# A change to a kernel

A Trainium2 kernel in Tile for eight cores. Each change is traced through the code before it is run; then its result is given, and at the end why.

## The inputs

From the reference program:

~~~python
kernel_name = 'mk_decoder_postln_d1_seqx_r8_6c7853'
~~~

The reference program's inputs, by name, type and shape, before any split over the cores:

~~~text
x: bfloat16 [32, 64, 256]
ctx_512: bfloat16 [32, 64, 64]
L0_attn_Wq: bfloat16 [256, 256]
L0_attn_bq: bfloat16 [256]
L0_attn_Wk: bfloat16 [256, 256]
L0_attn_bk: bfloat16 [256]
L0_attn_Wv: bfloat16 [256, 256]
L0_attn_bv: bfloat16 [256]
L0_attn_Wo: bfloat16 [256, 256]
L0_attn_bo: bfloat16 [256]
L0_attn_alibi_slopes: bfloat16 [16]
L0_ffn_gate_w: bfloat16 [64, 256]
L0_ffn_w_gate_up: bfloat16 [64, 352, 256]
L0_ffn_w_down: bfloat16 [64, 256, 176]
L0_ffn_ws_gate_up: bfloat16 [704, 256]
L0_ffn_ws_down: bfloat16 [256, 352]
~~~

## The kernel

This version passes the check below. Parts that the changes do not touch are left out, as marked.

~~~python
import numpy as np
import concourse.bass as bass
from concourse import mybir
from concourse.kernels.custom_comms import mesh
BF = mybir.dt.bfloat16
F16 = mybir.dt.float16
F32 = mybir.dt.float32
ALU = mybir.AluOpType
AF = mybir.ActivationFunctionType
AX = mybir.AxisListType
C = 64
CAP = 64
HC = 48
ORDER = ("a1 a2 b1 a3 b2 w4 a4 b3 k a5 b4 a6 b5 w3 a7 a8 b6 a9 w5 a10 b7 a11 w4 b8 a12 z b9 a13 w2 b10 a14 b11 a15 "
         "b12 w1 b13 a16 a17 b14 a18 b15 w2 b16 a19 b17 w3 a20 w3 b18 a21 v w2 b19 b20 a22 b21 s a23 b22 a24 u w2 "
         "b23 P b24 t R Q S")
W = dict(x=6, w=1, s=3, v=8, k=0)
NEG = -30000.0
def input_shard_spec():
    ax = ("core_a", "core_b", "hbm")
    return {
        "x": (ax, None, None),
        "ctx_512": (ax, None, None),
        "L0_ffn_w_gate_up": (ax, None, None),
        "L0_ffn_w_down": (ax, None, None),
    }
def bc(ap, axis, n):
    u = ap.unsqueeze(axis)
    shape = list(u.shape)
    shape[axis] = n
    return u.broadcast_to(shape)
def np_bf16(a):
    import ml_dtypes
    return np.asarray(a, dtype=np.float32).astype(ml_dtypes.bfloat16)
def kernel(tc, ins, outs):
    nc = tc.nc
    G = [list(range(8))]
    V, S, PL, PE = nc.vector, nc.scalar, nc.gpsimd, nc.tensor
    p = np.arange(128)
    ident_np = np.eye(128)
    tri_np = (p[:, None] < p[None, :]).astype(np.float32)
    causal_np = np.where((p[:, None] % 64) >= np.arange(64)[None, :], 0.0, NEG).astype(np.float16)
    kmask_np = (p[:, None] // 8 % 4 == np.arange(4)[None, :]).astype(np.float32)
    pos = np.tile(np.arange(64), 4)
    posr_np = np.zeros((128, 256))
    posr_np[0], posr_np[1], posr_np[2] = 1.0, pos, -pos
    aug = np.zeros((128, 2, 4, 4, 32), np.float32)
    aug[2, 0, :, :, 17] = 1.0
    aug[1, 1, :, :, 16] = 1.0
    import ml_dtypes
    words = np.concatenate([
        np_bf16(ident_np).view(np.uint16), np_bf16(tri_np).view(np.uint16), causal_np.view(np.uint16),
        np_bf16(posr_np).view(np.uint16), kmask_np.view(np.uint16).reshape(128, 8)], 1)
    ctab = nc.inline_tensor(np.ascontiguousarray(words).view(ml_dtypes.bfloat16), name="ctab")
    rtab = nc.inline_tensor(np_bf16(aug.reshape(128, 1024)), name="rtab")
    sel_np = (np.arange(64)[:, None, None] % 32 == np.arange(8)[None, :, None]) * np.ones((64, 8, 64))
    stab = nc.inline_tensor(np_bf16(sel_np.reshape(64, 512)), name="stab")
    with tc.sbuf_pool(name="sb", bufs=1) as sb, tc.sbuf_pool(name="wk", bufs=2) as wk, \
            tc.psum_pool(name="ps", bufs=6) as ps, tc.psum_pool(name="pa", bufs=1) as pa:
        def T(shape, dt, name, tag=None):
            return sb.tile(shape, dt, name=name, tag=tag or name)
        spare_bank = []
        def PS(shape, dt, name):
            if not spare_bank:
                return ps.tile(shape, dt, name=name, tag="ps")
            ap = spare_bank.pop()[0:shape[0]]
            n = int(np.prod(shape[1:]))
            ap = (ap.bitcast(BF) if dt == BF else ap)[:, 0:n]
            if len(shape) == 2:
                return ap
            names = " ".join("abcd"[:len(shape) - 1])
            return ap.rearrange(f"p ({names}) -> p {names}", **dict(zip("abcd", shape[1:])))
        def zero(eng, ap):
            eng.memset(ap, 0.0)
        xflat = ins["x"][:].rearrange("b s d -> (b s) d")
        dum = T([128, 8], F32, "dum")
        augt = T([128, 2, 4, 128], BF, "augt")
        WqP = T([128, 2, 2, 512], BF, "WqP", tag="QT")
        wsrc = T([128, 512], BF, "wsrc")
        V.memset(wsrc[:].bitcast(F32), 1.0)
        V.memset(dum[:], 0.0)
        def warm(n):
            if n:
                out = spare_bank.pop() if spare_bank else ps.tile([128, 512], F32, name="wt", tag="ps")[:]
                for _ in range(n):
                    PE.matmul(out, lhsT=wsrc[:, 0:128], rhs=wsrc[:], start=True, stop=True, skip_group_check=True)
                spare_bank.append(out)
        x_tm = T([128, 2, 256], BF, "x_tm")
        nc.sync.dma_start(out=x_tm[:], in_=xflat.rearrange("(t p) d -> p t d", p=128))
        WT = {n: T([128, 2, 256], BF, n + "T") for n in ("Wq", "Wk", "Wv", "Wo")}
# ... lines 91 to 94 left out
        nc.scalar.dma_start(out=ct[:, 128:584], in_=ctab[:, 128:584])
        ident, tri = ct[:, 0:128], ct[:, 128:256]
        cmt = ct[:, 256:320].bitcast(F16)
        posr = ct[:, 320:576]
        cft = ct[:, 576:584].bitcast(F32)
        nc.scalar.dma_start(out=augt[:].rearrange("p a g c -> p (a g c)"), in_=rtab[:, :])
        S.activation(dum[:, 0:1], dum[:, 1:2], AF.Tanh)
        bia = T([1, 5, 256], BF, "bia")
        slopes = lambda: PL.dma_start(out=bia[:, 4, 0:16], in_=ins["L0_attn_alibi_slopes"][:].rearrange("(o h) -> o h", o=1))
        for i, n in enumerate(("bq", "bk", "bv", "bo")):
            PL.dma_start(out=bia[:, i, :], in_=ins["L0_attn_" + n][:].rearrange("(o c) -> o c", o=1))
            if i == 0:
                slopes()
        ctx_dup = T([128, 4, 64], BF, "ctx_dup")
        cb2 = ins["ctx_512"][:].rearrange("b s d -> s b d")
        PL.dma_start(out=ctx_dup[0:64], in_=cb2)
        PL.dma_start(out=ctx_dup[64:128], in_=cb2)
        sel = T([64, 8, 64], BF, "sel")
        PL.dma_start(out=sel[:], in_=stab[:, :].rearrange("p (h k) -> p h k", h=8))
        gT = T([128, 2, 64], BF, "gT")
        nc.sync.dma_start_transpose(out=gT[:], in_=ins["L0_ffn_gate_w"][:, :])
        wsT = T([128, 2, 704], BF, "wsT")
        nc.sync.dma_start_transpose(out=wsT[:], in_=ins["L0_ffn_ws_gate_up"][:, :])
        wgT = T([128, 2, 2816], BF, "wgT")
        nc.sync.dma_start_transpose(out=wgT[:], in_=ins["L0_ffn_w_gate_up"][:].rearrange("e f h -> (e f) h"))
        wd_flat = ins["L0_ffn_w_down"][:].rearrange("e h f -> (e h f)")
        wd_rows = ins["L0_ffn_w_down"][:].rearrange("e h f -> (e h) f")
        wsd = T([128, 3, 256], BF, "wsd")
        for m, c0 in enumerate((0, 128, 224)):
            nc.sync.dma_start_transpose(out=wsd[:, m:m + 1, :], in_=ins["L0_ffn_ws_down"][:, c0:c0 + 128])
        wd1 = T([128, 1, 2048], BF, "wd1")
        nc.sync.dma_start_transpose(out=wd1[:], in_=wd_rows[:, 0:128])
        wd2e = T([64, 2048], BF, "wd2e")
        wd2o = T([128, 1, 2048], BF, "wd2o")
        nc.sync.dma_start_transpose(out=wd2o[:], in_=wd_rows[:, 48:176])
        engs = mybir.EngineType
        with tc.manual_schedule(engines={engs.PE, engs.Activation, engs.DVE, engs.Pool}):
# ... lines 132 to 146 left out
            SENT = -3.0e38
# ... lines 148 to 152 left out
            cmf = T([128, 64, 16], F16, "cmf")
            S.copy(cmf[:], bc(cmt, 2, 16))
            xTp = PS([128, 2, 256], BF, "xTp")
            for t in range(2):
                for kt in range(2):
                    PE.transpose(xTp[:, kt, t * 128:(t + 1) * 128], x_tm[:, t, kt * 128:(kt + 1) * 128], ident)
            for w, n in enumerate(("Wq", "Wk")):
                for kt in range(2):
# ... lines 161 to 218 left out
            PL.tensor_copy(ctx_bd[64:128, :, :, 8:16], ctx_dup[64:128].rearrange("p b (g d) -> p b g d", g=8))
            pv = PS([128, 4, 128], F32, "pv")
            for b in range(4):
                for h2 in range(2):
                    for kt in range(2):
                        PE.matmul(pv[h2 * 64:h2 * 64 + 64, b, :], lhsT=xT[:, kt, b * 64:(b + 1) * 64],
                                  rhs=WT["Wv"][:, kt, :].rearrange("p (m h c) -> p m h c", m=8, h=2)[:, :, h2, :],
                                  start=(kt == 0), stop=False, skip_group_check=True)
                    PE.matmul(pv[h2 * 64:h2 * 64 + 64, b, :], lhsT=posr[:, 0:64],
                              rhs=bvt[:, 0, :].rearrange("p (m h c) -> p m h c", m=8, h=2)[:, :, h2, :],
                              start=False, stop=True, skip_group_check=True)
            pvv = pv[:].rearrange("p b (m c) -> p b m c", m=8)
            pc = PS([128, 2, 2, 128], BF, "pc")
            for t in range(2):
                for hh in range(2):
                    PE.transpose(pc[:, t, hh, :], ctx_rep[:, t].rearrange("p g r d -> p (g r d)")[:, hh * 128:(hh + 1) * 128], ident)
            ctxT = T([128, 2, 2, 128], BF, "ctxT")
            S.copy(V_bd[0:64, :, :, 0:16], pvv[0:64])
            S.copy(V_bd[64:128, :, :, 16:32], pvv[64:128])
            S.copy(ctxT[:], pc[:])
            warm(W["v"])
            km = T([128, 2, 2, 4, 128], BF, "km")
            def make_km():
                for h in range(4):
                    S.activation(km[:, :, :, h].rearrange("p t h c -> p (t h) c"),
                                 ctxT[:].rearrange("p t h c -> p (t h) c"), AF.Identity, scale=cft[:, h:h + 1])
# ... lines 245 to 252 left out
            x1T = T([128, 2, 256], BF, "x1T")
            r2 = T([128, 2, 256], F32, "r2")
            x2 = T([128, 2, 256], F32, "x2")
            x2b = T([128, 2, 256], BF, "x2b")
            x2l = T([128, 2, 256], BF, "x2l")
            x2c = T([128, 2, 256], BF, "x2c")
            x2T = T([128, 2, 256], BF, "x2T")
            t8 = T([128, 2, 8], F32, "t8")
            nm = T([128, 2], F32, "nm")
            ex = T([128, 2, 64], F32, "ex")
            Z = T([128, 2], F32, "Z")
            rep = T([128, 2, 66], F32, "rep")
            mask = T([128, 2, 64], BF, "mask")
            PL.memset(t8[:, :, :], SENT)
            Qs = [T([128, 128, 8], BF, f"Q{t}") for t in range(2)]
            for t in range(2):
                PL.memset(Qs[t][:].rearrange("p (e c) s -> p e c s", e=2)[:, :, HC - HC * t:CAP - HC * t], 0.0)
            iot = T([128, 2, C, 8], BF, "iot")
            PL.iota(iot[:], pattern=[[0, 2], [1, C], [0, 8]], base=1, channel_multiplier=0, allow_small_or_imprecise_dtypes=True)
            def ln_stats(r, nm_, t):
                st = T([128, 6], F32, f"{nm_}st{t}")
                mv = T([128, 2], F32, f"{nm_}mv{t}")
                ve = T([128, 1], F32, f"{nm_}ve{t}")
                rstd = T([128, 1], F32, f"{nm_}rstd{t}")
                V.bn_stats(st[:], r)
                V.bn_aggr(mv[:], st[:])
                V.tensor_scalar(ve[:], mv[:, 1:2], 1e-5, None, op0=ALU.add)
                PL.tensor_tensor(rstd[:], ve[:], mhalf[:, 0:1], op=ALU.pow)
                return mv, rstd
            def ln_center(r, st, out):
                V.tensor_scalar(out, r, st[0][:, 0:1], None, op0=ALU.subtract)
            def ln_bias(st, nm_, t):
                neg = T([128, 1], F32, f"{nm_}neg{t}")
                nb = T([128, 1], F32, f"{nm_}nb{t}")
                PL.tensor_scalar(neg[:], st[0][:, 0:1], -1.0, None, op0=ALU.mult)
                PL.tensor_tensor(nb[:], neg[:], st[1][:], op=ALU.mult)
                return nb
            jes = lambda ap: ap.rearrange("p (s j e) -> p j e s", s=8, j=4)
            rank = T([128, 2, 4, 2, 8], BF, "rank")
            base = T([128, 64], BF, "base")
            ov0 = T([128, 64], BF, "ov0")
            lo = (0, CAP - HC)
            hold = []
            nmxs = [T([128, 4, 32], BF, f"nmx{t}") for t in range(2)]
            for t in range(2):
                zero(PL, nmxs[t][:].rearrange("p i c -> p (i c)").bitcast(F32))
            def chain(t):
                for h in ((slice(0, 8), slice(8, 16)) if t == 0 else (slice(0, 16),)):
                    V.tensor_tensor(thm[:, t, :, h], th[:, t, :, h], cmf[:, :, h], op=ALU.add)
                V.tensor_tensor(mf[:, t], thm[:, t, 0:32], thm[:, t, 32:64], op=ALU.max)
                V.tensor_tensor(mf[:, t, 0:16], mf[:, t, 0:16], mf[:, t, 16:32], op=ALU.max)
                V.tensor_reduce(mx[:, t], mf[:, t, 0:16].rearrange("p k h -> p h k"), axis=AX.X, op=ALU.max)
                V.tensor_tensor(ths[:, t], thm[:, t], bc(mx[:, t], 1, 64), op=ALU.subtract)
                yield
                S.activation(Pm[:, t], ths[:, t].rearrange("p k h -> p h k"), AF.Exp, scale=30.0)
                yield
                pt = PS([128, 8, 128], BF, "pt")
                for m in range(8):
                    PE.transpose(pt[:, m, :], Pm[:, t, 2 * m:2 * m + 2, :].rearrange("p h k -> p (h k)"), ident)
                PT = wk.tile([128, 8, 128], BF, name="PT", tag="PT")
                S.copy(PT[:, 0:4], pt[:, 0:4])
                V.tensor_copy(PT[:, 4:8], pt[:, 4:8])
                yield
                po = PS([128, 8, 34], F32, "po")
                for m in range(8):
                    for bb in range(2):
                        PE.matmul(po[bb * 64:bb * 64 + 64, m, :], lhsT=PT[:, m, bb * 64:bb * 64 + 64],
                                  rhs=V_bd[:, 2 * t + bb, m, :], start=True, stop=True, skip_group_check=True)
                rs = wk.tile([128, 8, 2], F32, name="rs", tag="rs")
                V.reciprocal(rs[:], po[:, :, 32:34])
                ob = wk.tile([128, 256], BF, name="ob", tag="ob")
                V.tensor_tensor(ob[:].rearrange("p (m h d) -> p m h d", m=8, h=2),
                                po[:, :, 0:32].rearrange("p m (h d) -> p m h d", h=2), bc(rs[:], 3, 16), op=ALU.mult)
                yield
                wo = PS([128, 256], F32, "wo")
# ... lines 328 to 352 left out
                PXT = T([128, 16, 128], BF, f"PXT{t}", tag=f"Y{2 + t}")
                pss = []
                for i in range(4):
                    if t == 0 and i >= 2:
                        pss.append(pa.tile([128, 2, 4, 64], F32, name=f"pss{i}", tag=f"acc{i - 2}"))
# ... lines 358 to 369 left out
                def transpose_probs(hf):
                    if hf == 0:
                        pt = PS([128, 8, 128], BF, "ptx")
                    else:
                        pt = pa.tile([128, 8, 128], BF, name="ptx", tag=f"acc{t}")
                    pts.append(pt)
                    for m in range(8):
                        PE.transpose(pt[:, m, :], Px[:, 16 * hf + 2 * m:16 * hf + 2 * m + 2, :].rearrange("p h k -> p (h k)"), ident)
# ... lines 378 to 410 left out
                rx = wk.tile([128, 16, 2], F32, name="rx", tag="rx")
                V.reciprocal(rx[:], pox[:, :, 16:18])
                xo = wk.tile([128, 256], F32, name="xo", tag="xo")
# ... lines 414 to 426 left out
                x2cT = wk.tile([128, 2, 128], BF, name="x2cT", tag="x2cT")
# ... lines 428 to 448 left out
                if t == 0:
                    pn0 = PS([128, 64], F32, "pn0")
                    PE.matmul(pn0[:], lhsT=onesm[:, :], rhs=mask[:, 0, :], start=True, stop=True)
                    V.tensor_scalar(base[:], pn0[:], float(CAP - HC), float(HC), op0=ALU.max, op1=ALU.min)
                    hold.append(pn0)
                yield
            P = T([128, 2, 4, 2, C, 8], BF, "P")
            def make_p(t, j, rk, c0=None, n=HC):
                c0 = lo[t] if c0 is None else c0
                V.tensor_tensor(P[:, t, j, :, c0:c0 + n], iot[:, :, c0:c0 + n], bc(rk[:, t, j], 2, n), op=ALU.is_equal)
            pgs = {}
            def shared_in(t):
                xp = PS([128, 2, 128], BF, "x2bTp")
                for hh in range(2):
                    PE.transpose(xp[:, hh, :], x2b[:, t, hh * 128:(hh + 1) * 128], ident)
                S.copy(x2T[:, :, t * 128:(t + 1) * 128], xp[:])
            def shared_up(t):
                for m, c0 in enumerate((0, 128, 224)):
                    if t == 0:
                        pgs[m] = PS([128, 2, 256], F32, "pgs")
                    for gu in range(2):
                        for hh in range(2):
                            PE.matmul(pgs[m][:, gu, t * 128:(t + 1) * 128], lhsT=wsT[:, hh, gu * 352 + c0:gu * 352 + c0 + 128],
                                      rhs=x2T[:, hh, t * 128:(t + 1) * 128], start=(hh == 0), stop=(hh == 1))
            chains = [chain(0), chain(1)]
            def step(t):
                next(chains[t], None)
            def zeros():
                zero(PL, wd2o[64:80, 0, :].bitcast(F32))
                nc.sync.dma_start(out=wd2e[:], in_=wd2o[64:128, 0, :])
                zero(PL, wsd[0:32, 2, :].bitcast(F32))
            side = {"k": make_km, "z": zeros, "v": lambda: shared_in(0), "u": lambda: shared_in(1), "s": lambda: shared_up(0), "t": lambda: shared_up(1),
                    "P": lambda: make_p(0, 0, rank), "Q": lambda: make_p(0, 1, rank), "R": lambda: make_p(1, 0, rank), "S": lambda: make_p(1, 1, rank)}
            for c in ORDER.split():
                if c[0] in "ab":
                    step("ab".index(c[0]))
                elif c[0] == "w":
                    warm(int(c[1:]))
                else:
                    side[c]()
            warm(W["k"])
# ... lines 490 to 492 left out
            S.activation(dum[:, 2:3], ex[:, 1, 0:1], AF.Silu)
            em = T([128, 2, 64], F32, "em")
            SS = T([128, 2], F32, "SS")
            den = T([128, 2], F32, "den")
            wgt = T([128, 2, 4, 2, 8], BF, "wgt")
            cnt = T([1, 64], BF, "cnt")
            def count():
                pcn = PS([128, 64], F32, "pcn")
                PE.matmul(pcn[:], lhsT=onesm[:, :], rhs=mask[:, 1, :], start=True, stop=False)
                PE.matmul(pcn[:], lhsT=ident, rhs=base[:], start=False, stop=True)
                V.tensor_scalar(cnt[:], pcn[0:1, :], float(-CAP), 0.0, op0=ALU.add, op1=ALU.max)
                V.tensor_tensor(cnt[:], cnt[:], ov0[0:1, :], op=ALU.add)
            cnts = T([1, 8, 64], BF, "cnts")
            mxc = T([1, 1], F32, "mxc")
            mxi = T([1, 1], mybir.dt.int32, "mxi")
            xsend = [T([128, 8, 2, 128], BF, f"xsend{j}", tag=f"XS{j}") for j in range(4)]
            xrecv = [T([128, 8, 2, 128], BF, f"xrecv{j}", tag=f"A{j}") for j in range(4)]
            ysend = [T([128, 8, 256], BF, f"ysend{j}", tag=f"XS{j}") for j in range(4)]
            yrecv = [T([128, 8, 256], BF, f"yrecv{j}", tag=f"Y{j}") for j in range(4)]
            sact = T([128, 3, 256], BF, "sact")
            QT = T([128, 2, 4, 8, 128], BF, "QT")
            acc = {}
            def send(j, rhs, spare=False, mine=()):
                for hf in range(2):
                    for hh in range(2):
                        if spare and hh == 1:
                            pd = pa.tile([128, 4, 128], F32, name="pd", tag=f"acc{hf}")
                        else:
                            pd = PS([128, 4, 128], F32, "pd")
                        for t in range(2):
                            cols, win = rhs(t, hf)
                            PE.matmul(win(pd[:]), lhsT=x2b[:, t, hh * 128:(hh + 1) * 128], rhs=cols,
                                      start=(t == 0), stop=(t == 1), skip_group_check=True)
                        if (hf, hh) in mine:
                            V.tensor_copy(xsend[j][:, hf * 4:hf * 4 + 4, hh, :], pd[:])
                        else:
                            S.copy(xsend[j][:, hf * 4:hf * 4 + 4, hh, :], pd[:])
                mesh.tile_mesh_alltoall_device(tc, xrecv[j][:].rearrange("p r h c -> p r (h c)"),
                                               xsend[j][:].rearrange("p r h c -> p r (h c)"),
                                               "R p S f -> S p R f", replica_groups=G, stream=f"x{j}")
            def dispatch(j, spare=False, mine=((0, 0),), full=False):
                def rhs(t, hf):
                    c0, n = (0, C) if full else (lo[t], HC)
                    return (P[:, t, j].rearrange("p e c s -> p s e c")[:, hf * 4:hf * 4 + 4, :, c0:c0 + n],
                            lambda pd: pd.rearrange("p s (e c) -> p s e c", e=2)[:, :, :, c0:c0 + n])
                send(j, rhs, spare, mine)
            def shared_act(ms):
                for m in ms:
                    ssil = wk.tile([128, 256], BF, name="ssil", tag="ob")
                    S.activation(ssil[:], pgs[m][:, 0, :], AF.Silu)
                    V.tensor_tensor(sact[:, m, :], pgs[m][:, 1, :], ssil[:], op=ALU.mult)
            def shared_down():
                for t in range(2):
                    acc[t] = pa.tile([128, 256], F32, name=f"acc{t}", tag=f"acc{t}")
                    for m in range(3):
                        PE.matmul(acc[t][:], lhsT=sact[:, m, t * 128:(t + 1) * 128], rhs=wsd[:, m, :], start=(m == 0), stop=False,
                                  skip_group_check=True)
                    for r in (x2b, x2l):
                        PE.matmul(acc[t][:], lhsT=ident, rhs=r[:, t], start=False, stop=False, skip_group_check=True)
            def make_q(j, c0=None, n=HC):
                for t in range(2):
                    c = lo[t] if c0 is None else c0
                    V.tensor_tensor(Qs[t][:].rearrange("p (e c) s -> p e c s", e=2)[:, :, c:c + n], P[:, t, j, :, c:c + n],
                                    bc(wgt[:, t, j], 2, n), op=ALU.mult)
            def make_qt(j):
                for t in range(2):
                    pq = PS([128, 8, 128], BF, "pqt")
                    for R in range(8):
                        PE.transpose(pq[:, R, :], Qs[t][:, :, R], ident)
                    S.copy(QT[:, t, j], pq[:])
            def combine(t, j, last=False):
                for R in range(8):
                    PE.matmul(acc[t][:], lhsT=QT[:, t, j, R, :], rhs=yrecv[j][:, R, :], start=False,
                              stop=(last and R == 7), skip_group_check=True)
            acts = {j: {} for j in range(4)}
            def glu(gu, tag):
                sg = wk.tile(list(gu[0].shape), BF, name="sg", tag="sg")
                a = wk.tile(list(gu[0].shape), BF, name=tag, tag=tag)
                S.activation(sg[:], gu[0][:], AF.Silu)
                V.tensor_tensor(a[:], gu[1][:], sg[:], op=ALU.mult)
                return a
            def up_rem(j):
                gu = []
                for k in range(2):
                    pg = PS([128, 2, 4, C], F32, f"pr{k}")
                    for hh in range(2):
                        for e2 in range(2):
                            for par in range(2):
                                c0 = (2 * j + e2) * 352 + k * 176 + 112
                                PE.matmul(pg[par * 64:par * 64 + 64, e2], lhsT=wgT[:, hh, c0:c0 + 64],
                                          rhs=xrecv[j][:, par::2, hh, e2 * 64:(e2 + 1) * 64],
                                          start=(hh == 0 and e2 == 0), stop=(hh == 1), skip_group_check=True)
                    gu.append(pg)
                acts[j]["r"] = glu(gu, "a2")
            def up_main(j):
                for e2 in range(2):
                    e = 2 * j + e2
                    gu = []
                    for k in range(2):
                        pg = PS([128, 8, C], F32, f"pg{k}")
                        for hh in range(2):
                            PE.matmul(pg[:], lhsT=wgT[:, hh, e * 352 + k * 176:e * 352 + k * 176 + 128],
                                      rhs=xrecv[j][:, :, hh, e2 * 64:(e2 + 1) * 64], start=(hh == 0), stop=(hh == 1))
                        gu.append(pg)
                    acts[j][e2] = glu(gu, f"a1{e2}")
            def down(j):
                banks = {}
                for hf in range(2):
                    for par in range(2):
                        py = banks[hf, par] = PS([128, 2, 256], F32, "py")
                        for k in range(2):
                            for e2 in range(2):
                                e = 2 * j + e2
                                PE.matmul(py[e2 * 64:e2 * 64 + 64, k, :], lhsT=acts[j][e2][:, 4 * hf + 2 * k + par, :],
                                          rhs=wd1[:, 0, e * 256:(e + 1) * 256], start=(k == 0), stop=False, skip_group_check=True)
                for hf in range(2):
                    for k in range(2):
                        for e2 in range(2):
                            for par in range(2):
                                e = 2 * j + e2
                                w2 = wd2e[:, e * 256:(e + 1) * 256] if par == 0 else wd2o[64:128, 0, e * 256:(e + 1) * 256]
                                PE.matmul(banks[hf, par][e2 * 64:e2 * 64 + 64, k, :],
                                          lhsT=acts[j]["r"][par * 64:par * 64 + 64, e2, 2 * hf + k, :], rhs=w2,
                                          start=False, stop=(k == 1), skip_group_check=True)
                    for par in range(2):
                        dst = ysend[j][:, 4 * hf + par:4 * hf + par + 3:2, :]
                        if par == 0:
                            V.tensor_copy(dst, banks[hf, par][:])
                        else:
                            S.copy(dst, banks[hf, par][:])
                mesh.tile_mesh_alltoall_device(tc, yrecv[j][:], ysend[j][:], "R p S f -> S p R f", replica_groups=G, stream=f"y{j}")
            o = outs[0][:].rearrange("b s d -> (b s) d").rearrange("(r t p) d -> t p r d", p=128, t=2)
# ... lines 625 to 627 left out
            def finish(t, cc, sems, split=False):
# ... lines 629 to 634 left out
                xc = wk.tile([128, 256], F32, name="xc", tag="xo")
                ln_center(acc[t][:], (mv, None), xc[:])
                V.reciprocal(std[:], std[:])
                V.tensor_scalar(of[:, t], xc[:], std[:], None, op0=ALU.mult)
                if late_out:
                    S.copy(dum[:, 4:5], of[:, t, 0:1])
                    late_out.pop()()
                for p0, n, sem in sems:
                    inc = cc.remote_dma_broadcast_einops(every[t][p0:p0 + n], of[p0:p0 + n, t], remote_sem=sem,
                                                         repeat="R p f -> S p R f")
                    cc.wait_inc(sem, inc, acquire=[every[t][p0:p0 + n]])
                    if split:
                        nc.sync.dma_start(out=o[t][0:64], in_=every[t][0:64])
                        late_out.append(lambda: nc.scalar.dma_start(out=o[t][64:128], in_=every[t][64:128]))
                    else:
                        (nc.sync if p0 == 0 else nc.scalar).dma_start(out=o[t][p0:p0 + n], in_=every[t][p0:p0 + n])
            eps = T([128, 1], F32, "eps")
            PL.memset(eps[:], 1e-5)
            def output():
                return tc.collective(replica_groups=G, shared_outs=[every[0][:], every[1][:]], sems=3, stream="o")
            for t in range(2):
                PL.tensor_tensor(x2l[:, t], x2[:, t], x2b[:, t], op=ALU.subtract)
            V.tensor_scalar(ov0[:], hold[0][:], float(-HC), 0.0, op0=ALU.add, op1=ALU.max)
            dispatch(0, True)
            make_p(0, 2, rank)
            make_p(1, 2, rank)
            dispatch(1, True)
            make_p(0, 3, rank)
            make_p(1, 3, rank)
            shared_act((0,))
            dispatch(2, True)
            shared_act((1,))
            dispatch(3, True)
            shared_act((2,))
            V.tensor_tensor(em[:], ex[:], mask[:], op=ALU.mult)
            V.tensor_reduce(SS[:], em[:], axis=AX.X, op=ALU.add)
            V.scalar_tensor_tensor(den[:], Z[:], 1e-20, SS[:], op0=ALU.mult, op1=ALU.add)
            V.reciprocal(den[:], den[:])
            for t in range(2):
                V.tensor_scalar(wgt[:, t], jes(em[:, t]), den[:, t:t + 1], None, op0=ALU.mult)
            make_q(0)
            up_rem(0)
            up_main(0)
            shared_down()
            up_rem(1)
            up_main(1)
            make_qt(0)
            make_q(1)
            count()
            mesh.tile_mesh_allgather_device(tc, cnts[:], cnt[:], "R p f -> S p R f", replica_groups=G, stream="n")
            down(0)
            up_rem(2)
            up_main(2)
            make_qt(1)
            make_q(2)
            down(1)
            up_rem(3)
            up_main(3)
            down(2)
            make_qt(2)
            make_q(3)
            V.tensor_reduce(mxc[:], cnts[:].rearrange("p r e -> p (r e)"), axis=AX.X, op=ALU.max)
            V.tensor_copy(mxi[:], mxc[:])
            down(3)
            make_qt(3)
            S.activation(dum[:, 3:4], eps[:], AF.Sqrt)
            with output() as cc:
                for t, sems in ((0, ((0, 128, cc.sems[0]),)), (1, ((0, 64, cc.sems[1]), (64, 64, cc.sems[2])))):
                    for j in range(4):
                        combine(t, j, j == 3)
                    finish(t, cc, sems, t == 0)
            load = nc.values_load(mxi[0:1, 0:1], min_val=0, max_val=256)
            rank2 = T([128, 2, 4, 2, 8], BF, "rank2")
            left = T([128, 2, 4, 2, 8], BF, "left")
            flat = lambda ap: ap.rearrange("p j e s -> p (j e s)")
            def fresh(n, js):
                for j in js:
                    xsend[j] = T([128, 8, 2, 128], BF, f"xs{n}{j}", tag=f"XS{j}")
                    xrecv[j] = T([128, 8, 2, 128], BF, f"xr{n}{j}", tag=f"A{j}")
            def fresh_y(n, j):
                ysend[j] = T([128, 8, 256], BF, f"ys{n}{j}", tag=f"XS{j}")
                yrecv[j] = T([128, 8, 256], BF, f"yr{n}{j}", tag=f"Y{j}")
            def again():
                with output() as cc:
                    for t in range(2):
                        finish(t, cc, ((0, 128, cc.sems[t]),))
            def compact():
                V.tensor_scalar(flat(left[:, 0]), flat(rank[:, 0]), float(-HC), None, op0=ALU.add)
                V.tensor_scalar(flat(rank2[:, 1]), flat(rank[:, 1]), float(CAP), None, op0=ALU.is_gt)
                V.scalar_tensor_tensor(left[:, 1], rank[:, 1], float(-CAP), jes(ov0[:]), op0=ALU.add, op1=ALU.add)
                V.tensor_tensor(flat(left[:, 1]), flat(left[:, 1]), flat(rank2[:, 1]), op=ALU.mult)
                fresh("c", (0,))
                Pc = [P[:, t, 0].rearrange("p a c s -> p (a c) s").rearrange("p (e c) s -> p e c s", e=8) for t in range(2)]
                az, azr = [[P[:, t, 1 + g].rearrange("p a c s -> p (a c s)").rearrange("p (e r c) -> p e r c", e=4, r=8)
                            for g in range(2)] for t in range(2)]
                for t in range(2):
                    PL.memset(P[:, t, 1:3].rearrange("p j a c s -> p (j a c s)"), 0.0)
                es = lambda ap: ap.rearrange("p j e s -> p (j e) s")
                for t in range(2):
                    V.tensor_tensor(Pc[t], bc(iot[:, 0, 0:16], 1, 8), bc(es(left[:, t]), 2, 16), op=ALU.is_equal)
                    V.tensor_tensor(Qs[t][:].rearrange("p (e c) s -> p e c s", e=8), Pc[t], bc(es(wgt[:, t]), 2, 16), op=ALU.mult)
                def rhs(t, hf):
                    return (Pc[t].rearrange("p e c s -> p s e c")[:, hf * 4:hf * 4 + 4],
                            lambda pd: pd.rearrange("p s (e c) -> p s e c", e=8))
                send(0, rhs, False, ((0, 0), (1, 1)))
                make_qt(0)
                xe = lambda hh, e: xrecv[0][:, :, hh, e * 16:(e + 1) * 16]
                for rem, rows, dst in ((0, 128, az), (112, 64, azr)):
                    for g in range(2):
                        gu = []
                        for k in range(2):
                            pg = PS([rows, 4, 8, 16], F32, f"pg{k}")
                            for q in range(4):
                                c0 = (4 * g + q) * 352 + k * 176 + rem
                                for hh in range(2):
                                    PE.matmul(pg[:, q], lhsT=wgT[:, hh, c0:c0 + rows], rhs=xe(hh, 4 * g + q),
                                              start=(hh == 0), stop=(hh == 1))
                            gu.append(pg)
                        sg = wk.tile([128, 4, 8, 16], BF, name="sg", tag="sg")
                        S.activation(sg[0:rows], gu[0][:], AF.Silu)
                        for e2 in range(2):
                            V.tensor_tensor(dst[g][0:rows, e2::2, :, e2 * 16:(e2 + 1) * 16], gu[1][:, e2::2], sg[0:rows, e2::2],
                                            op=ALU.mult)
                fresh_y("c", 0)
                for R2 in range(4):
                    py = PS([128, 2, 256], F32, "py")
                    for k in range(2):
                        R = 2 * R2 + k
                        for a, w in ((az, wd1[:, 0]), (azr, wd2e)):
                            rows = 128 if a is az else 64
                            for e2 in range(2):
                                for j in range(4):
                                    e = 2 * j + e2
                                    PE.matmul(py[32 * j:32 * j + 32, k], lhsT=a[e // 4][0:rows, e % 4, R, :],
                                              rhs=w[:, e * 256:(e + 1) * 256], start=(k == 0 and e2 == 0 and a is az),
                                              stop=(k == 1 and e2 == 1 and a is azr),
                                              tile_position=(0, 32 * j), skip_group_check=True)
                    V.tensor_copy(ysend[0][:, 2 * R2:2 * R2 + 2, :], py[:])
                mesh.tile_mesh_alltoall_device(tc, yrecv[0][:], ysend[0][:], "R p S f -> S p R f", replica_groups=G, stream="y0")
                for t in range(2):
                    combine(t, 0, True)
                again()
            def extra(n):
                V.tensor_scalar(rank2[:].rearrange("p t j e s -> p (t j e s)"), left[:].rearrange("p t j e s -> p (t j e s)"),
                                -float(16 + C * n), None, op0=ALU.add)
                fresh(n, range(4))
                for j in range(4):
                    for t in range(2):
                        make_p(t, j, rank2, 0, C)
                    dispatch(j, full=True)
                for j in range(4):
                    make_q(j, 0, C)
                    make_qt(j)
                    up_rem(j)
                    up_main(j)
                    fresh_y(n, j)
                    down(j)
                for t in range(2):
                    for j in range(4):
                        combine(t, j, j == 3)
                again()
                if 16 + (n + 1) * C < 256 - CAP:
                    with tc.If(load > 16 + (n + 1) * C):
                        extra(n + 1)
            with tc.If(load > 0):
                compact()
                with tc.If(load > 16):
                    extra(0)
~~~

## The check

Each version is built for the chip and then run in the instruction-level simulator with its race detector on. The run must end, and the outputs must be finite and agree with the reference within bounds. A version can fail by a data race, a semaphore race, a deadlock, NaN or inf, wrong values, a read of memory that it has not written, or a refusal by the build. The simulator fills memory that was never written with NaN and refuses most reads of bytes that still belong to an earlier tile. Tile gives a tile its slot at its first write; tiles of one tag take their slots in the order in which the code first writes them, while other ready work may be reordered; a deadlock over slots is found when the kernel is built.

## Change 1, to the kernel above

~~~diff
--- before.py
+++ after.py
@@ -53,6 +53,12 @@
         np_bf16(posr_np).view(np.uint16), kmask_np.view(np.uint16).reshape(128, 8)], 1)
     ctab = nc.inline_tensor(np.ascontiguousarray(words).view(ml_dtypes.bfloat16), name="ctab")
     rtab = nc.inline_tensor(np_bf16(aug.reshape(128, 1024)), name="rtab")
+    sa, sb_ = np.arange(64) // 8, np.arange(64) % 8 + 1
+    coef = np.zeros((4, 32, 2, 64), np.float32)
+    for e in range(2):
+        coef[:, 4 * e, e], coef[:, 4 * e + 1, e], coef[:, 4 * e + 2, e], coef[:, 4 * e + 3, e] = -2.0, 4 * sa, 4 * sb_, 1.0
+    coef[:, 8] = -2.0 * (sa ** 2 + sb_ ** 2)
+    qtab = nc.inline_tensor(np_bf16(coef.reshape(128, 128)), name="qtab")
     sel_np = (np.arange(64)[:, None, None] % 32 == np.arange(8)[None, :, None]) * np.ones((64, 8, 64))
     stab = nc.inline_tensor(np_bf16(sel_np.reshape(64, 512)), name="stab")
     with tc.sbuf_pool(name="sb", bufs=1) as sb, tc.sbuf_pool(name="wk", bufs=2) as wk, \
@@ -111,6 +117,8 @@
         PL.dma_start(out=ctx_dup[64:128], in_=cb2)
         sel = T([64, 8, 64], BF, "sel")
         PL.dma_start(out=sel[:], in_=stab[:, :].rearrange("p (h k) -> p h k", h=8))
+        cq = T([128, 128], BF, "cq")
+        nc.scalar.dma_start(out=cq[:], in_=qtab[:, :])
         gT = T([128, 2, 64], BF, "gT")
         nc.sync.dma_start_transpose(out=gT[:], in_=ins["L0_ffn_gate_w"][:, :])
         wsT = T([128, 2, 704], BF, "wsT")
@@ -265,8 +273,10 @@
             mask = T([128, 2, 64], BF, "mask")
             PL.memset(t8[:, :, :], SENT)
             Qs = [T([128, 128, 8], BF, f"Q{t}") for t in range(2)]
-            for t in range(2):
-                PL.memset(Qs[t][:].rearrange("p (e c) s -> p e c s", e=2)[:, :, HC - HC * t:CAP - HC * t], 0.0)
+            Ft = T([128, 2, 4, 2, 4, 32], BF, "Ft")
+            PL.memset(Ft[:].rearrange("p t j h g r -> p (t j h g) r"), 0.0)
+            PL.memset(Ft[:].rearrange("p t j h g r -> p (t j h g) r")[:, :, 8:9], 1.0)
+            feat = Ft[:, :, :, :, :, 0:8].rearrange("p t j h g (e k) -> p (t j) e (h g) k", e=2)
             iot = T([128, 2, C, 8], BF, "iot")
             PL.iota(iot[:], pattern=[[0, 2], [1, C], [0, 8]], base=1, channel_multiplier=0, allow_small_or_imprecise_dtypes=True)
             def ln_stats(r, nm_, t):
@@ -505,6 +515,21 @@
             cnts = T([1, 8, 64], BF, "cnts")
             mxc = T([1, 1], F32, "mxc")
             mxi = T([1, 1], mybir.dt.int32, "mxi")
+            MAGIC = 12582912.0
+            rk = rank[:].rearrange("p t j e s -> p (t j) e s")
+            dm = T([128, 8, 2, 8], F32, "dm")
+            dq = T([128, 8, 2, 8], F32, "dq")
+            fits = T([128, 4, 2, 8], BF, "fits")
+            def features():
+                fa, fb = feat[:, :, :, :, 1], feat[:, :, :, :, 2]
+                PL.tensor_scalar(dm[:], rk, 0.125, MAGIC - 0.5625, op0=ALU.mult, op1=ALU.add)
+                PL.tensor_scalar(fa, dm[:], -MAGIC, None, op0=ALU.add)
+                PL.tensor_scalar(dm[:], fa, -8.0, None, op0=ALU.mult)
+                PL.tensor_tensor(fb, dm[:], rk, op=ALU.add)
+                PL.tensor_tensor(dm[:], fa, fa, op=ALU.mult)
+                PL.tensor_tensor(dq[:], fb, fb, op=ALU.mult)
+                PL.tensor_tensor(feat[:, :, :, :, 0], dm[:], dq[:], op=ALU.add)
+                PL.tensor_scalar(fits[:], rank[:, 0], float(HC), None, op0=ALU.is_le)
             xsend = [T([128, 8, 2, 128], BF, f"xsend{j}", tag=f"XS{j}") for j in range(4)]
             xrecv = [T([128, 8, 2, 128], BF, f"xrecv{j}", tag=f"A{j}") for j in range(4)]
             ysend = [T([128, 8, 256], BF, f"ysend{j}", tag=f"XS{j}") for j in range(4)]
@@ -554,7 +579,33 @@
                     c = lo[t] if c0 is None else c0
                     V.tensor_tensor(Qs[t][:].rearrange("p (e c) s -> p e c s", e=2)[:, :, c:c + n], P[:, t, j, :, c:c + n],
                                     bc(wgt[:, t, j], 2, n), op=ALU.mult)
+            FT = T([128, 4, 2, 2, 128], BF, "FT")
+            def transpose_features():
+                for jp in range(2):
+                    pf = PS([128, 2, 2, 2, 128], BF, "pf")
+                    for j2 in range(2):
+                        for h in range(2):
+                            for t in range(2):
+                                PE.transpose(pf[:, j2, h, t, :], Ft[:, t, 2 * jp + j2, h].rearrange("p g r -> p (g r)"), ident)
+                    if jp == 0:
+                        V.tensor_copy(FT[:, 0:2], pf[:])
+                    else:
+                        S.copy(FT[:, 2:4], pf[:])
             def make_qt(j):
+                banks = [PS([128, 2, 2, 128], F32, "pq") for g in range(4)]
+                for h in range(2):
+                    for g in range(4):
+                        r = slice(32 * g, 32 * g + 32)
+                        PE.matmul(banks[g][:, h].rearrange("p t k -> p (t k)"), lhsT=cq[r, :],
+                                  rhs=FT[r, j, h].rearrange("p t k -> p (t k)"), start=(h == 0), stop=True,
+                                  skip_group_check=True)
+                for g in range(4):
+                    dst = QT[:, :, j, g::4, :].rearrange("p t h k -> p h t k")
+                    if g % 2:
+                        S.activation(dst, banks[g][:], AF.Relu)
+                    else:
+                        V.tensor_scalar(dst, banks[g][:], 0.0, None, op0=ALU.max)
+            def transpose_q(j):
                 for t in range(2):
                     pq = PS([128, 8, 128], BF, "pqt")
                     for R in range(8):
@@ -656,6 +707,7 @@
                 PL.tensor_tensor(x2l[:, t], x2[:, t], x2b[:, t], op=ALU.subtract)
             V.tensor_scalar(ov0[:], hold[0][:], float(-HC), 0.0, op0=ALU.add, op1=ALU.max)
             dispatch(0, True)
+            features()
             make_p(0, 2, rank)
             make_p(1, 2, rank)
             dispatch(1, True)
@@ -671,28 +723,29 @@
             V.scalar_tensor_tensor(den[:], Z[:], 1e-20, SS[:], op0=ALU.mult, op1=ALU.add)
             V.reciprocal(den[:], den[:])
             for t in range(2):
-                V.tensor_scalar(wgt[:, t], jes(em[:, t]), den[:, t:t + 1], None, op0=ALU.mult)
-            make_q(0)
+                fw = feat[:, 4 * t:4 * t + 4, :, :, 3]
+                if t == 0:
+                    V.scalar_tensor_tensor(fw, jes(em[:, t]), den[:, t:t + 1], fits[:], op0=ALU.mult, op1=ALU.mult)
+                else:
+                    V.tensor_scalar(fw, jes(em[:, t]), den[:, t:t + 1], None, op0=ALU.mult)
             up_rem(0)
             up_main(0)
             shared_down()
+            transpose_features()
             up_rem(1)
             up_main(1)
             make_qt(0)
-            make_q(1)
             count()
             mesh.tile_mesh_allgather_device(tc, cnts[:], cnt[:], "R p f -> S p R f", replica_groups=G, stream="n")
             down(0)
             up_rem(2)
             up_main(2)
             make_qt(1)
-            make_q(2)
             down(1)
             up_rem(3)
             up_main(3)
             down(2)
             make_qt(2)
-            make_q(3)
             V.tensor_reduce(mxc[:], cnts[:].rearrange("p r e -> p (r e)"), axis=AX.X, op=ALU.max)
             V.tensor_copy(mxi[:], mxc[:])
             down(3)
@@ -723,6 +776,8 @@
                 V.tensor_scalar(flat(rank2[:, 1]), flat(rank[:, 1]), float(CAP), None, op0=ALU.is_gt)
                 V.scalar_tensor_tensor(left[:, 1], rank[:, 1], float(-CAP), jes(ov0[:]), op0=ALU.add, op1=ALU.add)
                 V.tensor_tensor(flat(left[:, 1]), flat(left[:, 1]), flat(rank2[:, 1]), op=ALU.mult)
+                for t in range(2):
+                    V.tensor_scalar(wgt[:, t], jes(em[:, t]), den[:, t:t + 1], None, op0=ALU.mult)
                 fresh("c", (0,))
                 Pc = [P[:, t, 0].rearrange("p a c s -> p (a c) s").rearrange("p (e c) s -> p e c s", e=8) for t in range(2)]
                 az, azr = [[P[:, t, 1 + g].rearrange("p a c s -> p (a c s)").rearrange("p (e r c) -> p e r c", e=4, r=8)
@@ -737,7 +792,7 @@
                     return (Pc[t].rearrange("p e c s -> p s e c")[:, hf * 4:hf * 4 + 4],
                             lambda pd: pd.rearrange("p s (e c) -> p s e c", e=8))
                 send(0, rhs, False, ((0, 0), (1, 1)))
-                make_qt(0)
+                transpose_q(0)
                 xe = lambda hh, e: xrecv[0][:, :, hh, e * 16:(e + 1) * 16]
                 for rem, rows, dst in ((0, 128, az), (112, 64, azr)):
                     for g in range(2):
@@ -784,7 +839,7 @@
                     dispatch(j, full=True)
                 for j in range(4):
                     make_q(j, 0, C)
-                    make_qt(j)
+                    transpose_q(j)
                     up_rem(j)
                     up_main(j)
                     fresh_y(n, j)
~~~

### Trace

**Step 1. Hunks in order.**
- `qtab`: new inline [128,128] bf16 table built from `coef`.
- `cq`: new SBUF tile, loaded on the scalar queue.
- `Qs` window memsets removed. New `Ft` [128,2,4,2,4,32] gets two Pool memsets, with the view `feat`.
- `rk`, `dm`, `dq`, `fits`, and `features()` on Pool.
- `FT`, `transpose_features()`, and a new `make_qt` on four fp32 `ps` banks. The old body becomes `transpose_q`.
- `features()` is called after `dispatch(0, True)`.
- The `wgt` write becomes a write of `fw`. The main-path `make_q` calls go, and `transpose_features()` is added.
- `compact` now writes `wgt`. `compact` and `extra` call `transpose_q`.

**Step 2. What should the arithmetic give?** For expert e the rows hold -2, 4·sa, 4·sb and 1, and row 8 holds -2(sa²+sb²). With features (fa²+fb², fa, fb, w) and constant 1, the sum is w - 2[(fa-sa)² + (fb-sb)²]. At a match it is w. At any other lattice point it is at most w-2, and Relu makes it 0, since w = em/SS is at most about 1. The table integers reach 226, so bf16 holds them exactly. The scheme therefore needs fa = (rank-1)//8 and fb = (rank-1)%8+1.

**Step 3. Do partitions and columns match the old QT?** `coef.reshape(128, 128)` puts group g at rows 32g to 32g+31 and columns at (e, c), which is the old (e c) order. `feat` splits s as (h g), so s = 4h+g. `QT[:, :, j, g::4, :]` selects R = g and g+4, that is h = 0 and 1. For g=0: R 0 and 4; for g=3: R 3 and 7. `"p t h k -> p h t k"` matches the bank's [h, t, k]. This layout is right.

**Step 4. PSUM in `make_qt`.** Each bank is 2·2·128·4 = 2048 B, exactly one bank. Group g is row tile 32g and owns `banks[g]`, so two row tiles never write one bank, the case that the Trainium skill's PSUM page warns of. At h=0 `start` clears the whole bank's bits and columns 0 to 255 are written. At h=1 no start is given; columns 256 to 511 have clear bits, so they are overwritten, not added. The row starts 0, 32, 64 and 96 are legal positions. Four of six `ps` slots are live at once, and their readers on V and S follow earlier `glu` and `down` evacuations, among other work, in program order. No wait circle shows.

**Step 5. `transpose_features`.** `pf` is 2·2·2·128 bf16 = 2 KiB, one bank, in bf16 to match its input. Each transpose takes 128 columns (4·32) of `Ft`, and `FT[:, 0:2]` and `FT[:, 2:4]` match [j2, h, t, k]. Is every byte of `Ft` written first? The full memset covers rows 0 to 31, and the second memset sets row 8. Features 0 to 2 come from `features()`, and feature 3 from `fw`, in V's program order before the call. No NaN enters here.

**Step 6. Removed producers.** `Qs` lost its memsets. In `compact` the view "(e c)" with 8·16 = 128 columns writes all of `Qs`, and in `extra`, `make_q(j, 0, C)` writes c 0 to 63 for both e. Each precedes `transpose_q`. `wgt` is written in `compact` before its first read, and `extra` is nested after that. These reads are covered.

**Step 7. The windows.** Token tile 0 formerly sent no rank above 48 in the main pass. `fits` is rank ≤ 48 and multiplies w, so such a rank gives Relu(0) = 0. For tile 1, rank 65 gives fa=8, and every sa is at most 7, so the result is 0. An unselected token has em = 0, hence w = 0. The window logic needs nothing more.

**Step 8. Is `fa` computed correctly?** The lines:
`PL.tensor_scalar(dm[:], rk, 0.125, MAGIC - 0.5625, op0=ALU.mult, op1=ALU.add)`
`PL.tensor_scalar(fa, dm[:], -MAGIC, None, op0=ALU.add)`
with `MAGIC = 12582912.0` = 1.5·2^23. Between 2^23 and 2^24 fp32 values are spaced by 1. `MAGIC - 0.5625` = 12582911.4375 is exact only in Python's double. The Trainium skill's page on scalar operands says that an instruction immediate is fp32; it says so for the Vector engine, while the GPSIMD page says that ordinary elementwise work computes in fp32. As fp32 the constant becomes 12582911, so the subtraction is 1, not 0.5625.

By hand, with ties to even:
- rank 1: 12582911.125 rounds to 12582911, fa = -1, fb = 9. Required (0, 1).
- rank 4: 12582911.5 ties to 12582912, fa = 0, fb = 4, right.
- rank 8: 12582912, fa = 0, fb = 8, right.
- rank 9: 12582912.125 rounds to 12582912, fa = 0, fb = 9. Required (1, 1).
- rank 12: 12582912.5 ties to 12582912, fa = 0, fb = 12, wrong.
- rank 17: 12582913.125 rounds to 12582913, fa = 1, fb = 9. Required (2, 1).
- rank 48: 12582917, fa = 5, fb = 8, right.

**Step 9. What does a wrong pair do?** For (0, 9) the nearest lattice point is (0, 8), with squared distance 1, so the value is w-2 and Relu gives 0. The token's column of QT is then zero for that expert. Three or four of each eight ranks lose their expert output. `combine` adds nothing for them, and nothing later restores them: `compact` takes only overflow ranks. The numbers stay finite. Only an evaluation that carried the immediate in double up to the store would give the intended rounding.

**Step 10. The other operands.** `fw` takes `den` as an fp32 pointer scalar with SBUF inputs all starting at partition 0. Pool touches only SBUF. The Relu and max evacuations read one PSUM input and write bf16 to SBUF. The added tiles take about 9.5 KiB per partition; the total cannot be formed from the printed part. `finish` is partly left out, but its `acc` input is already wrong.

**Step 11. Forecast.** No race, deadlock or unwritten read was found. The fault met first is the fp32 rounding of `MAGIC - 0.5625`, which hits about half of all ranks in every run. The forecast is finite but wrong output; the remaining doubt is whether the simulator holds the immediate wider than fp32.

Verdict before the run: it gives wrong values (chance of passing: 23 in 100).

### Result

The version was refused by the build.

~~~text
AssertionError: scalar_tensor_tensor: out lowers to [[2048, 128], [256, 4], [4, 2], [32, 8]], which has 3 free dimensions of more than one element; the compiler back end takes at most two besides the partition dimension (contiguous dimensions merge: slice or rearrange the operand so that they do, or issue one scalar_tensor_tensor per outer index) (the compiler back end: "ScalarTensorTensor instruction requires 2D or 3D inputs")
~~~

## Why change 1 failed

Another version passed the same check. Against the failing version:

~~~diff
--- before.py
+++ after.py
@@ -522,8 +522,8 @@
             fits = T([128, 4, 2, 8], BF, "fits")
             def features():
                 fa, fb = feat[:, :, :, :, 1], feat[:, :, :, :, 2]
-                PL.tensor_scalar(dm[:], rk, 0.125, MAGIC - 0.5625, op0=ALU.mult, op1=ALU.add)
-                PL.tensor_scalar(fa, dm[:], -MAGIC, None, op0=ALU.add)
+                PL.tensor_scalar(dm[:], rk, 0.125, -0.5625, op0=ALU.mult, op1=ALU.add)
+                PL.tensor_scalar(fa, dm[:], MAGIC, -MAGIC, op0=ALU.add, op1=ALU.add)
                 PL.tensor_scalar(dm[:], fa, -8.0, None, op0=ALU.mult)
                 PL.tensor_tensor(fb, dm[:], rk, op=ALU.add)
                 PL.tensor_tensor(dm[:], fa, fa, op=ALU.mult)
@@ -724,32 +724,31 @@
             V.reciprocal(den[:], den[:])
             for t in range(2):
                 fw = feat[:, 4 * t:4 * t + 4, :, :, 3]
+                V.tensor_scalar(fw, jes(em[:, t]), den[:, t:t + 1], None, op0=ALU.mult)
                 if t == 0:
-                    V.scalar_tensor_tensor(fw, jes(em[:, t]), den[:, t:t + 1], fits[:], op0=ALU.mult, op1=ALU.mult)
-                else:
-                    V.tensor_scalar(fw, jes(em[:, t]), den[:, t:t + 1], None, op0=ALU.mult)
+                    PL.tensor_tensor(fw, fw, fits[:], op=ALU.mult)
             up_rem(0)
             up_main(0)
             shared_down()
-            transpose_features()
             up_rem(1)
             up_main(1)
+            transpose_features()
+            down(0)
+            up_rem(2)
             make_qt(0)
+            up_main(2)
             count()
             mesh.tile_mesh_allgather_device(tc, cnts[:], cnt[:], "R p f -> S p R f", replica_groups=G, stream="n")
-            down(0)
-            up_rem(2)
-            up_main(2)
-            make_qt(1)
             down(1)
             up_rem(3)
+            make_qt(1)
             up_main(3)
+            make_qt(2)
             down(2)
-            make_qt(2)
+            make_qt(3)
             V.tensor_reduce(mxc[:], cnts[:].rearrange("p r e -> p (r e)"), axis=AX.X, op=ALU.max)
             V.tensor_copy(mxi[:], mxc[:])
             down(3)
-            make_qt(3)
             S.activation(dum[:, 3:4], eps[:], AF.Sqrt)
             with output() as cc:
                 for t, sems in ((0, ((0, 128, cc.sems[0]),)), (1, ((0, 64, cc.sems[1]), (64, 64, cc.sems[2])))):
~~~

The call is `V.scalar_tensor_tensor(fw, jes(em[:, t]), den[:, t:t + 1], fits[:], op0=ALU.mult, op1=ALU.mult)`, issued for `t == 0`.

`Ft` has 2·4·2·4·32 = 2048 elements a partition. In `feat`, `"p t j h g (e k) -> p (t j) e (h g) k"` gives j step 256, e step 4 and (h g) step 32. With t and k fixed, `fw` is [256, 4], [4, 2], [32, 8] behind the partition entry [2048, 128], which is the printed pattern.

Neighbouring dimensions merge when the outer step equals the inner step times its count. Here 256 is not 4·2 and 4 is not 32·8, so three remain. j would merge with (h g), since 32·8 = 256, but e stands between them. `fits[:]` is contiguous, and in `jes(em[:, t])` j (step 2) and e (step 1, count 2) merge, so only the output breaks the rule.

The rule, at most two free dimensions for this instruction, comes from the message.

The repair writes `fw` with `V.tensor_scalar` for both t and multiplies by `fits` in `PL.tensor_tensor(fw, fw, fits[:], op=ALU.mult)`. It removes the instruction that has the limit and keeps the product, so it is a cure.

On a chip. The build refuses this version, so no program exists and nothing reaches a chip.

The trace in hindsight. Step 10 went wrong. It judged `fw` by engine, memory, start partition and scalar dtype ("takes `den` as an fp32 pointer scalar with SBUF inputs all starting at partition 0") and never lowered the output to steps and counts. It assumed that any strided view suits any Vector instruction. The `feat` rearrange shows e between j and (h g). The passing kernel's own `scalar_tensor_tensor` calls stay within two: `left[:, 1]` is contiguous and `jes(ov0[:])` merges j with e. That contrast was a cue.

Steps 8 and 9 name a second fault, the fp32 rounding of `MAGIC - 0.5625`. The recount agrees if the immediate is fp32: 3 of ranks 1 to 8 and 4 of ranks 9 to 16 come out wrong. No run reached it: not run. The passing version does not have it; it adds `-0.5625` first and then `MAGIC, -MAGIC`.

Step 11 ranked that fault first, although a build refusal precedes any value.

To carry over. When a change adds a `scalar_tensor_tensor` on a rearranged slice, reduce each tensor operand to steps and counts, merge what is contiguous, and check that at most two free dimensions are left.
